# A change to a kernel

A Trainium2 kernel in raw Bass. Each change is traced through the code before it is run; then its result is given, and at the end why.

## The inputs

From the reference program:

~~~python
kernel_name = 'mk_early_fusion_embed_d4_tok_img256_r4_62a28f'
~~~

The reference program's inputs, by name, type and shape:

~~~text
x: float32 [4, 64, 64, 1]
x_txt: int32 [4, 512]
L0_tok_p_w: float32 [32, 3]
L0_tok_p_b: float32 [32]
L0_tok_fw: float32 [4, 2, 32, 32, 12, 12, 2]
L0_tok_w1_w: float32 [4, 32, 32]
L0_tok_w1_b: float32 [4, 32]
L0_tok_w2_w: float32 [4, 32, 32]
L0_tok_w2_b: float32 [4, 32]
L0_tok_q1_w: float32 [4, 32]
L0_tok_q1_b: float32 [4]
L0_tok_q2_w: float32 [1, 4]
L0_tok_q2_b: float32 [1]
L0_txt_turns: float32 [50257, 4]
L0_txt_poly_coeffs: float32 [4, 5, 64]
L0_attn_ln1_g: float32 [64]
L0_attn_ln1_b: float32 [64]
L0_attn_qkv_w: float32 [64, 192]
L0_attn_qkv_b: float32 [192]
L0_attn_bias_table: float32 [1023]
L0_attn_scale: float32 []
L0_attn_proj_w: float32 [64, 64]
L0_attn_proj_b: float32 [64]
L0_attn_ln2_g: float32 [64]
L0_attn_ln2_b: float32 [64]
L0_ffn_hl_w: float32 [4, 16, 64]
L0_ffn_hl_b: float32 [4, 16]
L0_ffn_wq: float32 [4, 4, 16, 16]
L0_ffn_wk: float32 [4, 16, 16]
L0_ffn_wv: float32 [4, 16, 16]
L0_ffn_gate_w: float32 [4, 4, 64]
L0_ffn_gate_b: float32 [4, 4]
L0_ffn_ln_g: float32 [16]
L0_ffn_ln_b: float32 [16]
L0_ffn_fc1_w: float32 [16, 16]
L0_ffn_fc1_b: float32 [16]
L0_ffn_fc2_w: float32 [16, 16]
L0_ffn_fc2_b: float32 [16]
L0_ffn_fnorm_g: float32 [16]
L0_ffn_fnorm_b: float32 [16]
L0_ffn_fgate_w: float32 [4, 64]
L1_attn_qkv_w: float32 [64, 192]
L1_attn_qkv_b: float32 [192]
L1_attn_proj_w: float32 [64, 64]
L1_attn_proj_b: float32 [64]
L1_attn_ln1_g: float32 [64]
L1_attn_ln1_b: float32 [64]
L1_attn_w1: float32 [64, 256]
L1_attn_b1: float32 [256]
L1_attn_w2: float32 [256, 64]
L1_attn_b2: float32 [64]
L1_attn_ln2_g: float32 [64]
L1_attn_ln2_b: float32 [64]
L1_ffn_ln1_w: float32 [64]
L1_ffn_ln2_w: float32 [64]
L1_ffn_wq: float32 [64, 64]
L1_ffn_wk: float32 [32, 64]
L1_ffn_wv: float32 [32, 64]
L1_ffn_wo: float32 [64, 64]
L1_ffn_router_w: float32 [8, 64]
L1_ffn_w1: float32 [8, 170, 64]
L1_ffn_w2: float32 [8, 64, 170]
L1_ffn_w3: float32 [8, 170, 64]
L2_attn_Wq: float32 [64, 64]
L2_attn_Wk: float32 [64, 64]
L2_attn_Wv: float32 [64, 64]
L2_attn_Wo: float32 [64, 64]
L2_ffn_Wg: float32 [64, 8]
L2_ffn_bg: float32 [8]
L2_ffn_W1: float32 [8, 64, 128]
L2_ffn_b1: float32 [8, 128]
L2_ffn_W2: float32 [8, 128, 64]
L2_ffn_b2: float32 [8, 64]
L3_attn_Wq: float32 [64, 64]
L3_attn_bq: float32 [64]
L3_attn_Wk: float32 [64, 64]
L3_attn_bk: float32 [64]
L3_attn_Wv: float32 [64, 64]
L3_attn_bv: float32 [64]
L3_ffn_gamma: float32 [64]
L3_ffn_beta: float32 [64]
L3_ffn_Wr: float32 [64, 8]
L3_ffn_br: float32 [8]
L3_ffn_W1: float32 [8, 64, 128]
L3_ffn_b1: float32 [8, 128]
L3_ffn_W2: float32 [8, 128, 64]
L3_ffn_b2: float32 [8, 64]
~~~

## The kernel

This version passes the check below. Parts that the changes do not touch are left out, as marked.

~~~python
from contextlib import ExitStack
import numpy as np
import concourse.bass as bass
from concourse import mybir
ALU = mybir.AluOpType
ACT = mybir.ActivationFunctionType
AX = mybir.AxisListType
F32 = mybir.dt.float32
BF16 = mybir.dt.bfloat16
I32 = mybir.dt.int32
U32 = mybir.dt.uint32
B, S, Q, T, D = 4, 576, 96, 6, 64
IMG, TXT = 64, 512
C, G, KX, KY, HALF = 32, 64, 24, 12, 288
NEG = -1.0e30
# ... lines 16 to 19 left out
        self.eng, self.sem, self.n = eng, sem, 0
# ... lines 21 to 24 left out
def wide(ap, shape):
    return ap.to_broadcast(shape)
# ... lines 27 to 29 left out
    for _ in range(4):
# ... lines 31 to 56 left out
def halves(ap):
    return ap.rearrange("p (c n) -> p c n", c=2)
class Attention:
    def __init__(self, nc, st, name, ps, maps, dv, causal, q_of, k_of, v_of, out_of, mask=None, strip=None):
        self.ps, self.maps, self.dv, self.causal = ps, maps, dv, causal
        self.q_of, self.k_of, self.v_of, self.out_of, self.mask, self.strip = q_of, k_of, v_of, out_of, mask, strip
        sb = lambda n, shape: st.enter_context(nc.sbuf_tensor(f"{name}_{n}", shape, F32))
        self.probs = sb("probs", [Q, 2, S])
        self.probs_t = sb("probs_t", [Q, 2, T, Q])
        self.neg_max = sb("neg_max", [Q, 4])
# ... lines 67 to 73 left out
        self.units = [(t, m) for t in range(T) for m in range(maps)]
# ... lines 75 to 81 left out
        turned = self.ps[0:Q, 4:6, :].rearrange("p b (k n) -> p (b k) n", n=128)
# ... lines 83 to 123 left out
    def vector(self, dve, link):
        n = len(self.units)
        turned = self.ps[0:Q, 4:6, :].rearrange("p b (k n) -> p (b k) n", n=128)
        for step in range(n + 2):
# ... lines 128 to 150 left out
            if step >= 2 and self.units[step - 2][1] == self.maps - 1:
# ... lines 152 to 156 left out
                prod = self.ps[0:Q, 6 + t % 2, 0:self.maps * self.dv].rearrange("p (m d) -> p m d", m=self.maps)
# ... lines 158 to 164 left out
class SplitAttention:
    def __init__(self, nc, st, name, ps, groups, members, ident, mask, mask_t, v1, out_of):
        self.ps, self.G, self.E, self.M = ps, groups, members, groups * members
        self.ident, self.mask, self.mask_t, self.v1, self.out_of = ident, mask, mask_t, v1, out_of
        sb = lambda n, shape, dt=F32: st.enter_context(nc.sbuf_tensor(f"{name}_{n}", shape, dt))
# ... lines 170 to 173 left out
        self.kT = sb("kT", [99, self.G, S], BF16)
        self.probs_t = sb("probs_t", [Q, 2, self.E, Q])
        self.neg_max = sb("neg_max", [Q, 2, self.M])
# ... lines 177 to 204 left out
    def copy_stacks(self, eng, copy, parity, done):
        for i, load in enumerate(self.loads):
# ... lines 207 to 210 left out
            if load[0] == "k":
                dst, n = self.kT[0:96, :, Q * t:Q * t + Q], self.G
            else:
                m = load[2] * self.per_bank
                dst, n = self.qT[0:96, m:m + self.per_bank, Q * t:Q * t + Q], self.per_bank
            copy(dst, self.bank16(i % 8, slice(0, 96), n)).then_inc(done, 1)
    def tensor_stacks(self, pe):
        for i, load in enumerate(self.loads):
# ... lines 219 to 223 left out
            if load[0] == "k":
                src, n = self.k_stack[:, t, :, :], self.G
            else:
                m = load[2] * self.per_bank
                src, n = self.q_stack[:, t, m:m + self.per_bank, :], self.per_bank
            dst = self.bank16(i % 8, slice(0, 96), n)
# ... lines 230 to 234 left out
    def tensor(self, pe):
        self.tensor_stacks(pe)
        M, E, G = self.M, self.E, self.G
        def scores(t, m):
# ... lines 239 to 244 left out
            dst = self.ps[0:Q, b:b + 2, :].rearrange("p b n -> p (b n)")
# ... lines 246 to 254 left out
        def turn_max(t):
            pe.wait_ge(self.parts_ready, t + 1)
            for r in range(self.rounds):
                dst = self.bank16(2 * r, slice(96, 99), self.per_bank)
# ... lines 259 to 261 left out
        def turned_scores(j):
# ... lines 263 to 267 left out
            dst = self.ps[0:Q, 4 + j % 2, 0:E * Q].rearrange("p (e n) -> p e n", e=E)
# ... lines 269 to 274 left out
        def product(j):
# ... lines 276 to 283 left out
            mm.then_inc(self.product_ready, 1)
# ... lines 285 to 303 left out
    def scalar(self, act):
        self.copy_stacks(act, act.copy, 1, self.stack_copied_s)
        j = 0
        for t in range(T):
# ... lines 308 to 312 left out
            for _ in range(self.G * (t + 1)):
                act.wait_ge(self.turned_ready, j + 1)
                if j >= 2:
                    act.wait_ge(self.product_ready, j - 1)
                act.activation(self.probs_t[:, j % 2, :, :],
                               self.ps[0:Q, 4 + j % 2, 0:self.E * Q].rearrange("p (e n) -> p e n", e=self.E),
                               ACT.Exp).then_inc(self.probs_ready, 1)
                j += 1
    def vector(self, dve, link):
        M = self.M
        self.copy_stacks(dve, dve.tensor_copy, 0, self.stack_copied_v)
        def finish(t):
            dve.wait_ge(self.product_ready, self.G * (t + 1) * (t + 2) // 2)
            prod = self.ps[0:Q, 6 + t % 2, 0:17 * M].rearrange("p (m d) -> p m d", m=M)
# ... lines 327 to 329 left out
            dve.sem_inc(self.out_ready, 1)
        for t in range(T):
            for m in range(M):
# ... lines 333 to 335 left out
                dve.tensor_reduce(self.neg_max[:, t % 2, m:m + 1], s, AX.X, ALU.max, negate=True).then_inc(self.max_ready, 1)
# ... lines 337 to 339 left out
            dve.sem_inc(self.parts_ready, 1)
# ... lines 341 to 343 left out
def build(nc, a, out, upto=99):
    ctx = ExitStack()
    with ctx:
        def sb(name, shape, dt=F32):
            return ctx.enter_context(nc.sbuf_tensor(name, shape, dt))
        ps = ctx.enter_context(nc.psum_tensor("ps", [128, 8, 512], F32))
        h_in = nc.dram_tensor("h_tokens", (B, S, D), F32, kind="Internal").ap()
        h_mid = nc.dram_tensor("h_after_attention", (B, S, D), F32, kind="Internal").ap()
        sx_all = nc.dram_tensor("head_inputs", (B, S, D), F32, kind="Internal").ap()
        ident = sb("ident", [128, 128])
        causal = sb("causal", [Q, Q])
        keep = sb("keep", [Q, Q])
# ... lines 356 to 361 stand in the diff
        ones = sb("ones", [1, Q])
        att_scale = sb("att_scale", [Q, 1])
        strip = sb("strip", [Q, S + S - Q])
        rows = {}
# ... lines 366 to 374 left out
                        ("l1a_qkv", 192), ("l1a_proj", 64), ("l1a_w1", 256), ("l3a_qkv", 192)):
            w[n] = sb("w_" + n, [D + 1, cols])
        for n, shape in (("l0f_qkv", [D, 384]),
                         ("l0f_gate", [128, 2, 8]), ("l0f_fgate", [D, 4]),
# ... lines 379 to 385 stand in the diff
            w[n] = sb("w_" + n, shape)
        h = sb("h", [Q, T, D])
        x = sb("x", [Q, T, D])
        y = sb("y", [Q, T, D])
        sq = sb("sq", [Q, T, D])
        st = sb("st", [Q, 4, 24])
        xT = sb("xT", [D + 1, S])
        yT = sb("yT", [D + 1, S])
        resid = sb("resid", [Q, T, D])
        previous = []
        class Stage:
            def __init__(self, name):
                self.name, self.st, self.sems = name, ExitStack(), []
            def sb(self, name, shape, dt=F32):
                return self.st.enter_context(nc.sbuf_tensor(f"{self.name}_{name}", shape, dt))
            def sem(self, name):
                s = ctx.enter_context(nc.semaphore(f"{self.name}_{name}"))
                self.sems.append(s)
                return s
# ... lines 405 to 422 left out
        def two(b, p):
            return ps[0:p, b:b + 2, 0:HALF]
        def tiles(b, width=D):
            return ps[0:Q, b, 0:T * width].rearrange("p (t n) -> p t n", t=T)
        def turn(pe, b, src, width=D):
            for t in range(T):
                mm = pe.transpose(ps[0:width, b + t // 3, Q * (t % 3):Q * (t % 3) + Q], src[:, t, :], ident[0:Q, 0:Q])
            return mm
        def by_feature(pe, b, weight, src):
            for c in range(2):
                mm = pe.matmul(ps[0:weight.shape[1], b + c, 0:HALF], weight, src[:, HALF * c:HALF * c + HALF],
                               start=True, stop=True)
            return mm
        def by_token(pe, b, src, weight):
            n = weight.shape[1]
            for t in range(T):
                mm = pe.matmul(ps[0:Q, b, n * t:n * t + n], src[:, Q * t:Q * t + Q], weight, start=True, stop=True)
            return mm
# ... lines 441 to 445 left out
        def softmax_last(dve, link, e, st):
            p, g, n = e.shape
            total = st[0:p, 0, 0:g]
# ... lines 449 to 455 left out
        def heads(t):
            return t[:, :, :].rearrange("p t (n d) -> p (t n) d", n=4)
        def layer0_ffn(b):
            with Stage("l0f") as sg:
                loaded, tensor_done, vector_done, scalar_done, vchain = (
                    sg.sem(n) for n in ("h_loaded", "tensor_step", "vector_step", "scalar_step", "vector_chain"))
                qk = sg.sb("qk", [Q, T, 20, 16])
                v1 = sg.sb("v1", [Q, T, 4, 17])
                live = sg.sb("live", [Q, T, D])
                ao = sg.sb("ao", [Q, T, 16, 16])
# ... lines 466 to 478 left out
                def _(dve):
# ... lines 480 to 503 left out
                    turned = ps[:, 0:3, :].rearrange("p b (k n) -> p (b k) n", n=128)[:, :, 0:Q]
# ... lines 505 to 552 left out
                def _(pe):
# ... lines 554 to 566 left out
                    for i in range(12):
                        src = ao[:, i // 2, 8 * (i % 2):8 * (i % 2) + 8, :].rearrange("p m d -> p (m d)")
# ... lines 569 to 587 left out
        def layer1_attention():
            with Stage("l1a") as sg:
                tensor_done, vector_done, scalar_done, vchain = (
                    sg.sem(n) for n in ("tensor_step", "vector_step", "scalar_step", "vector_chain"))
                qk = sg.sb("qk", [Q, T, 2, D])
                v1 = sg.sb("v1", [Q, T, D + 1])
                qT = sg.sb("qT", [D, S])
                kT = sg.sb("kT", [D, S])
# ... lines 596 to 676 left out
                def _(pe):
# ... lines 678 to 711 left out
                    for t in range(T):
                        dst = ps[0:Q, 6, D * t:D * t + D]
# ... lines 714 to 724 left out
        def layer1_ffn():
            with Stage("l1f") as sg:
# ... lines 727 to 737 left out
                kT = sg.sb("kT", [128, S])
                ao = sg.sb("ao", [Q, T, D])
# ... lines 740 to 754 left out
                units = [(e, c, n) for e in range(8) for c in range(2) for n in range(2)]
# ... lines 756 to 759 left out
                def _(dve):
# ... lines 761 to 769 left out
                    flat = ps[0:Q, 2:4, :].rearrange("p b n -> p (b n)")[:, 0:768]
# ... lines 771 to 801 left out
                    dve.sem_inc(vector_done, 1)
# ... lines 803 to 805 left out
                    total = st[:, 0, 0:T]
# ... lines 807 to 816 left out
                    for u, (e, c, n) in enumerate(units):
# ... lines 818 to 820 left out
                        dve.tensor_tensor(hidden[:, e % 2, c, HALF * n:HALF * n + HALF], silu[:, u % 2, :],
                                          ps[0:HP, 2 + u % 2, 0:HALF], ALU.mult).then_inc(hidden_ready, 1)
# ... lines 823 to 827 left out
                def _(act):
                    att.scalar(act)
                    act.wait_ge(vector_done, 9)
                    act.activation(probs[:, :, :], probs[:, :, :], ACT.Exp).then_inc(scalar_done, 1)
                    for u in range(len(units)):
# ... lines 833 to 835 left out
                        act.activation(silu[:, u % 2, :], ps[0:HP, u % 2, 0:HALF], ACT.Silu).then_inc(silu_ready, 1)
                @block.tensor
                def _(pe):
                    pe.wait_ge(vector_done, 1)
                    turn(pe, 0, y).then_inc(tensor_done, 1)
# ... lines 841 to 846 left out
                    turn(pe, 0, qp[:, :, :, :].rearrange("p t n d -> p t (n d)"), 128).then_inc(tensor_done, 1)
                    turn(pe, 4, kp[:, :, :, :].rearrange("p t n d -> p t (n d)"), 128).then_inc(tensor_done, 1)
# ... lines 849 to 851 left out
                    turn(pe, 0, ao).then_inc(tensor_done, 1)
                    pe.wait_ge(vector_done, 6)
                    by_token(pe, 2, yT[0:D, :], w["l1f_wo"][:, :]).then_inc(tensor_done, 1)
                    pe.wait_ge(vector_done, 7)
                    turn(pe, 4, y).then_inc(tensor_done, 1)
                    pe.wait_ge(vector_done, 8)
                    by_token(pe, 6, yT[0:D, :], w["l1f_router"][:, :]).then_inc(tensor_done, 1)
# ... lines 859 to 867 left out
                    for u, (e, c, n) in enumerate(units):
                        if u >= 2:
                            pe.wait_ge(hidden_ready, u - 1)
                        for bank, m in ((u % 2, "l1f_w1"), (2 + u % 2, "l1f_w3")):
                            mm = pe.matmul(ps[0:HP, bank, 0:HALF], w[m][:, e, HP * c:HP * c + HP],
                                           yT[0:D, HALF * n:HALF * n + HALF], start=True, stop=True)
                        mm.then_inc(up_ready, 1)
                        if c == n == 1 and e >= 1:
# ... lines 876 to 922 stand in the diff
                @block.vector
                def _(dve):
                    link = Chain(dve, vchain)
                    layer_norm(dve, link, x[:, :, :], h[:, :, :], sq[:, :, :], st, 1e-5)
# ... lines 927 to 1032 stand in the diff
                    sg.sem(n) for n in ("tensor_step", "vector_step", "scalar_step", "vector_chain"))
                qT = sg.sb("qT", [D, S])
                kT = sg.sb("kT", [D, S])
                v = sg.sb("v", [Q, T, D])
                o = sg.sb("o", [Q, T, D])
                att = Attention(nc, sg.st, "l3a_att", ps, 1, D, False,
                                lambda m, t: qT[:, Q * t:Q * t + Q], lambda m, s, e: kT[:, s:e],
# ... lines 1040 to 1046 left out
                def _(dve):
                    link = Chain(dve, vchain)
                    layer_norm(dve, link, x[:, :, :], h[:, :, :], sq[:, :, :], st, 1e-5)
                    dve.sem_inc(vector_done, 1)
                    dve.wait_ge(tensor_done, 1)
                    dve.tensor_copy(halves(xT[0:D, :]), two(0, D)).then_inc(vector_done, 1)
                    dve.wait_ge(tensor_done, 3)
                    dve.tensor_copy(halves(kT[:, :]), two(4, D)).then_inc(vector_done, 1)
# ... lines 1055 to 1058 left out
                def _(act):
                    act.wait_ge(tensor_done, 2)
                    act.mul(halves(qT[:, :]), two(2, D), 0.125).then_inc(scalar_done, 1)
                    act.wait_ge(tensor_done, 4)
                    act.copy(v[:, :, :], tiles(6)).then_inc(scalar_done, 1)
                    att.scalar(act)
                @block.tensor
                def _(pe):
                    pe.wait_ge(vector_done, 1)
                    turn(pe, 0, x).then_inc(tensor_done, 1)
                    pe.wait_ge(vector_done, 2)
                    by_feature(pe, 2, w["l3a_qkv"][:, 0:64], xT).then_inc(tensor_done, 1)
                    by_feature(pe, 4, w["l3a_qkv"][:, 64:128], xT).then_inc(tensor_done, 1)
                    by_token(pe, 6, xT, w["l3a_qkv"][:, 128:192]).then_inc(tensor_done, 1)
# ... lines 1073 to 1075 left out
        def moe_layer(name, bias_row, router, w1, b1, w2, b2, soft):
            with Stage(name) as sg:
                tensor_done, vector_done, scalar_done, vchain = (
                    sg.sem(n) for n in ("tensor_step", "vector_step", "scalar_step", "vector_chain"))
                up_ready, hidden_ready, down_ready, added = (
                    sg.sem(n) for n in ("up_ready", "hidden_ready", "down_ready", "added"))
# ... lines 1082 to 1096 left out
                def _(dve):
# ... lines 1098 to 1102 left out
                    dve.sem_inc(vector_done, 1)
                    dve.wait_ge(tensor_done, 1)
                    dve.tensor_copy(halves(xT[0:D, :]), two(0, D)).then_inc(vector_done, 1)
# ... lines 1106 to 1137 left out
                def _(act):
# ... lines 1139 to 1141 left out
                    for u in range(16):
# ... lines 1143 to 1146 left out
                        act.activation(hidden[:, e % 2, HALF * n:HALF * n + HALF], ps[:, n, 0:HALF], ACT.Gelu,
                                       bias=b1[:, e:e + 1]).then_inc(hidden_ready, 1)
                @block.tensor
                def _(pe):
# ... lines 1151 to 1154 left out
                    def down(e):
# ... lines 1156 to 1158 left out
                        by_token(pe, 4 + e % 2, hidden[:, e % 2, :], w2[:, e, :]).then_inc(down_ready, 1)
# ... lines 1160 to 1169 left out
                    turn(pe, 2, share, 8).then_inc(tensor_done, 1)
                    pe.wait_ge(vector_done, 5)
                    by_token(pe, 7, shareT, b2[:, :]).then_inc(tensor_done, 1)
        def row1(ap, n, p=Q):
            return wide(ap.rearrange("(a n) -> a n", a=1), [p, n])
        with Stage("load") as sg:
            loaded = sg.sem("loaded")
            zeroed = sg.sem("zeroed")
            tables_loaded = sg.sem("tables_loaded")
# ... lines 1179 to 1181 left out
            def _(dve):
# ... lines 1183 to 1185 left out
                dve.memset(xT[D:D + 1, :], 1.0).then_inc(zeroed, 1)
# ... lines 1187 to 1192 left out
            def _(sp):
                def load(dst, src):
                    sp.dma_start(dst, src).then_inc(loaded, 16)
                    count[0] += 16
                for dst, src in ((ident, "c_ident"), (causal, "c_causal"), (keep, "c_keep")):
                    sp.dma_start(dst[:, :], a[src]).then_inc(tables_loaded, 16)
# ... lines 1199 to 1211 left out
                def with_bias(n, weight, bias):
                    load(w[n][0:D, :], weight)
                    load(w[n][D:D + 1, :], bias.rearrange("(a n) -> a n", a=1))
# ... lines 1215 to 1220 left out
                for j, n in enumerate("qkv"):
# ... lines 1222 to 1225 left out
                load(w["l1f_qkv"][:, 0:64], a["l1_wqT"])
                load(w["l1f_qkv"][:, 64:96], a["l1_wkT"])
                load(w["l1f_qkv"][:, 96:128], a["l1_wvT"])
                load(w["l1f_wo"][:, :], a["l1_woT"])
                load(w["l1f_router"][:, :], a["l1_routerT"])
# ... lines 1231 to 1238 stand in the diff
                    load(w[f"l{l}f_w1"][:, :, :], a[f"L{l}_ffn_W1"].rearrange("e d h -> d e h"))
                    load(w[f"l{l}f_w2"][:, :, :], a[f"L{l}_ffn_W2"].rearrange("e h d -> h e d"))
                    load(w[f"l{l}f_b2"][:, :], a[f"L{l}_ffn_b2"])
                    load(w[f"l{l}f_b1"][:, :], a[f"l{l}_b1T"])
                sp.wait_ge(zeroed, 7)
# ... lines 1244 to 1260 left out
        with nc.Fori(0, B) as b:
            with Stage("l0a") as sg:
                loaded = sg.sem("h_loaded")
                tensor_done = sg.sem("tensor_step")
                vector_done = sg.sem("vector_step")
                scalar_done = sg.sem("scalar_step")
                vchain = sg.sem("vector_chain")
                stored = sg.sem("stored")
                qT = sg.sb("qT", [D, S])
                kT = sg.sb("kT", [D, S])
# ... lines 1271 to 1288 left out
                def _(dve):
# ... lines 1290 to 1297 left out
                    dve.tensor_copy(halves(xT[0:D, :]), two(0, D)).then_inc(vector_done, 1)
                    dve.wait_ge(tensor_done, 3)
                    dve.tensor_copy(halves(kT[:, :]), two(4, D)).then_inc(vector_done, 1)
# ... lines 1301 to 1303 left out
                    dve.tensor_copy(halves(yT[0:D, :]), two(0, D)).then_inc(vector_done, 1)
# ... lines 1305 to 1310 left out
                    dve.sem_inc(vector_done, 2)
                    layer_norm(dve, link, x[:, :, :], h[:, :, :], sq[:, :, :], st, 1e-5)
                    dve.sem_inc(vector_done, 1)
# ... lines 1314 to 1391 left out
def fourier(nc, a, ps, ident, h_in, Stage, clear_previous, end_of_pass):
    NX = G // 2
    with ExitStack() as keepers:
        def sb(name, shape, dt=F32):
            return keepers.enter_context(nc.sbuf_tensor("fno_" + name, shape, dt))
# ... lines 1397 to 1467 left out
        with nc.Fori(0, 4) as layer:
            with Stage("fno") as sg:
# ... lines 1470 to 1589 left out
                def _(dve):
# ... lines 1591 to 1599 left out
                    for g in range(4):
                        for b in range(B):
                            for k in range(2):
                                src = ps[C * b:C * b + C, k, 0:288].rearrange("p (y c k) -> p y c k", y=6, c=2)
                                ins = dve.tensor_copy(modes[C * g:C * g + C, b, 6 * k:6 * k + 6, :, :],
# ... lines 1605 to 1607 left out
                    flat = modes[:, :, :, :, :].rearrange("p b y c k -> p (b y) c k")
# ... lines 1609 to 1611 left out
                    for j3 in range(2):
                        dve.wait_ge(did["mix"], j3 + 1)
                        for g in range(4):
                            k0 = 6 * g + 3 * j3
                            for b in range(B):
                                src = ps[C * g:C * g + C, 2 * g + j3, 0:288].rearrange("p (j y c b) -> p j (y c) b", j=3, y=KY, c=2)
                                dst = mixed[:, b, :, :, k0:k0 + 3].rearrange("p y c j -> p j (y c)")
                                ins = dve.tensor_copy(dst, src[:, :, :, b])
# ... lines 1620 to 1629 left out
                    for k in range(8):
                        dve.wait_ge(did["conv2"], k + 1)
                        part = field[:, 4 * k:4 * k + 4, :]
# ... lines 1633 to 1635 left out
        with Stage("img") as sg:
            turned, copied, read, acted, done, fin = (sg.sem(n) for n in
# ... lines 1638 to 1677 left out
def text(nc, a, ps, ident, h_in, Stage, clear_previous):
    N = 16
    with Stage("txt") as sg:
# ... lines 1681 to 1690 left out
        loaded, gathered, ready, turned, copied, made, stored, vchain, emb_done = (sg.sem(n) for n in (
# ... lines 1692 to 1710 left out
        def _(dve):
            link = Chain(dve, vchain)
            dve.wait_ge(gathered, 16 * N)
            flat = lambda t: t[:, :, :].rearrange("p n t -> p (n t)")
# ... lines 1715 to 1725 left out
            for d in range(2, 5):
                ins = dve.tensor_tensor(pw[:, :, d], pw[:, :, d - 1], flat(whole), ALU.mult)
                link(ins)
            dve.sem_inc(ready, 1)
            for k in range(4):
                dve.wait_ge(turned, k + 1)
# ... lines 1732 to 1736 left out
        def _(pe):
            pe.wait_ge(ready, 1)
            for n in range(N):
                mm = pe.transpose(ps[0:20, n // 4, 128 * (n % 4):128 * (n % 4) + 128],
                                  powers[:, n, :, :].rearrange("p t d -> p (t d)"), ident[:, :])
                if n % 4 == 3:
                    mm.then_inc(turned, 1)
# ... lines 1744 to 1747 left out
                               start=True, stop=True)
                if n % 8 == 7:
                    mm.then_inc(made, 1)
def tables():
    f = np.float32
# ... lines 1753 to 1758 stand in the diff
    fr = np.outer(np.arange(S, dtype=f), inv)
    t["c_cos"] = np.ascontiguousarray(np.cos(fr).astype(f).reshape(T, Q, 8).transpose(1, 0, 2))
    t["c_sin"] = np.ascontiguousarray(np.sin(fr).astype(f).reshape(T, Q, 8).transpose(1, 0, 2))
    xs = np.arange(G)
    ky = np.arange(KY)
    kx = np.concatenate([np.arange(12), np.arange(G - 12, G)])
    ty = 2 * np.pi * ((xs[:, None] * ky[None, :]) % G) / G
    tx = 2 * np.pi * ((xs[:, None] * kx[None, :]) % G) / G
    yf = np.zeros((2, G, 2, KY, 2))
    for p in range(2):
        yf[p, :, p, :, 0], yf[p, :, p, :, 1] = np.cos(ty), -np.sin(ty)
    t["c_y_fwd"] = yf.reshape(128, 48).astype(f)
    xf = np.zeros((2, G, 2, KX))
    xf[0, :, 0], xf[0, :, 1], xf[1, :, 0], xf[1, :, 1] = np.cos(tx), -np.sin(tx), np.sin(tx), np.cos(tx)
    t["c_x_fwd"] = (xf.reshape(128, 48) / G).astype(f)
    xi = np.zeros((2, KX, 2, G))
# ... lines 1775 to 1784 left out
def layouts(v):
    o = dict(v)
    c = np.ascontiguousarray
    idx = np.clip(np.arange(Q)[:, None] * 0 + (np.arange(S + S - Q)[None, :] - np.arange(Q)[:, None]) - (S - Q) + S - 1,
                  0, v["L0_attn_bias_table"].shape[0] - 1)
    o["bias_strip"] = c(v["L0_attn_bias_table"][idx])
    o["hl_wT"] = c(v["L0_ffn_hl_w"].reshape(64, 64).T)
# ... lines 1792 to 1795 left out
    o["l0_fc1T"] = c(v["L0_ffn_fc1_w"].T)
    o["l0_fc2T"] = c(v["L0_ffn_fc2_w"].T)
    o["l0_fgateT"] = c(v["L0_ffn_fgate_w"].T)
    for n, s in (("l1_wqT", "wq"), ("l1_wkT", "wk"), ("l1_wvT", "wv"), ("l1_woT", "wo"), ("l1_routerT", "router_w")):
        o[n] = c(v["L1_ffn_" + s].T)
# ... lines 1801 to 1808 stand in the diff
    o["w1_T"] = c(v["L0_tok_w1_w"].transpose(0, 2, 1))
    o["w2_T"] = c(v["L0_tok_w2_w"].transpose(0, 2, 1))
    o["q1_T"] = c(v["L0_tok_q1_w"].T)
    o["q2_T"] = c(v["L0_tok_q2_w"].T)
    used = ("bias_table", "hl_w", "ffn_wq", "ffn_wk", "ffn_wv", "ffn_wo", "gate_w", "fc1_w", "fc2_w", "router_w",
# ... lines 1814 to 1816 left out
def prepare(nc, inputs, upto=99):
    arrays = {}
    args = {}
    for name, x in {**layouts({k: np.asarray(x) for k, x in inputs.items()}), **tables()}.items():
        if x.ndim == 0:
            x = x.reshape(1)
        arrays["in_" + name] = np.ascontiguousarray(x)
# ... lines 1824 to 1834 left out
~~~

## The check

Each version is built for the chip and then run in the instruction-level simulator with its race detector on. The run must end, and the outputs must be finite and agree with the reference within bounds. A version can fail by a data race, a semaphore race, a deadlock, NaN or inf, wrong values, a read of memory that it has not written, or a refusal by the build. The simulator fills memory that was never written with NaN and refuses most reads of bytes that still belong to an earlier tile.

## Change 1, to the kernel above

~~~diff
--- before.py
+++ after.py
@@ -356,6 +356,7 @@
         ident16 = sb("ident16", [Q, Q], BF16)
         mask16 = sb("mask16", [Q, Q], BF16)
         mask16_t = sb("mask16_t", [Q, Q], BF16)
+        causal32 = sb("causal32", [128, 32])
         iota8 = sb("iota8", [Q, 8])
         cos_t = sb("cos_t", [Q, T, 8])
         sin_t = sb("sin_t", [Q, T, 8])
@@ -379,7 +380,7 @@
                          ("l1a_w2", [128, 2, 64]), ("l1a_b2", [1, 64]),
                          ("l1f_qkv", [D, 128]), ("l1f_wo", [D, 64]), ("l1f_router", [D, 8]),
                          ("l1f_w1", [D, 8, HID]), ("l1f_w3", [D, 8, HID]), ("l1f_w2", [HP, 8, 2, D]),
-                         ("l2a_q", [D, 64]), ("l2a_k", [D, 64]), ("l2a_v", [D, 64]), ("l2a_o", [D, 64]),
+                         ("l2a_q", [D, 64]), ("l2a_k", [D, 64]), ("l2a_v", [16, 4, D]), ("l2a_o", [16, 4, D]),
                          ("l2f_g", [D, 8]), ("l2f_w1", [D, 8, 128]), ("l2f_w2", [128, 8, D]), ("l2f_b2", [8, D]),
                          ("l3f_r", [D, 8]), ("l3f_w1", [D, 8, 128]), ("l3f_w2", [128, 8, D]), ("l3f_b2", [8, D]),
                          ("l2f_b1", [128, 8]), ("l3f_b1", [128, 8])):
@@ -876,47 +877,34 @@
                             down(e - 1)
                     down(7)
         def layer2_attention():
+            H, R = 4, D // 2
+            NT = S // R
+            KC = (S + 127) // 128
+            COLS = 6 * R
             with Stage("l2a") as sg:
                 tensor_done, vector_done, scalar_done, vchain = (
                     sg.sem(n) for n in ("tensor_step", "vector_step", "scalar_step", "vector_chain"))
-                spread, spread_copied, best_ready, exp_ready, weights_ready, turned, turned_copied, product_ready = (
-                    sg.sem(n) for n in ("spread", "spread_copied", "best_ready", "exp_ready", "weights_ready", "turned",
-                                        "turned_copied", "product_ready"))
-                q = sg.sb("q", [Q, T, D])
+                pick_ready, folded, spread, spread_copied, paired, best_ready, exp_ready, total_ready, diagonal_ready, turned, \
+                    turned_copied, product_ready = (sg.sem(n) for n in (
+                        "pick_ready", "folded", "spread", "spread_copied", "paired_passes", "best_ready", "exp_ready", "total_ready",
+                        "diagonal_ready", "turned", "turned_copied", "product_ready"))
+                q = sg.sb("q", [128, NT, 16])
                 kT = sg.sb("kT", [D, S])
-                v = sg.sb("v", [Q, T, D])
-                keys = sg.sb("keys", [Q, 2, 16, S])
-                score = sg.sb("score", [Q, 2, S])
-                taken = sg.sb("taken", [Q, 2, S])
-                weight = sg.sb("weight", [Q, 2, S])
-                weightT = sg.sb("weightT", [Q, 2, T, Q])
-                best = sg.sb("best", [Q, 2, 8])
-                neg_max = sg.sb("neg_max", [Q, 2])
-                total = sg.sb("total", [Q, T, 4])
-                ao = sg.sb("ao", [Q, T, D])
+                wvo = sg.sb("wvo", [D, H, D])
+                vo = sg.sb("vo", [128, KC, H, D])
+                pick = sg.sb("pick", [D, 16, H, R])
+                keys = sg.sb("keys", [128, 16, S])
+                score = sg.sb("score", [128, 4, S])
+                taken = sg.sb("taken", [128, 2, S])
+                weight = sg.sb("weight", [128, 4, S])
+                diagonal = sg.sb("diagonal", [128, 2, 128])
+                weightT = sg.sb("weightT", [128, 2, KC, 128])
+                best = sg.sb("best", [128, 4, 8])
+                neg_max = sg.sb("neg_max", [128, 4])
+                total = sg.sb("total", [128, 4])
                 block = sg.block()
-                units = [(n, t) for n in range(4) for t in range(T)]
-                turned_ps = ps[0:Q, 4:6, :].rearrange("p b (k n) -> p (b k) n", n=128)
-                def copy_turned(act, i):
-                    act.wait_ge(turned, i + 1)
-                    if i >= 2:
-                        act.wait_ge(product_ready, i - 1)
-                    k = units[i][1] + 1
-                    act.copy(weightT[:, i % 2, 0:k, :], turned_ps[:, 0:k, 0:Q]).then_inc(turned_copied, 1)
-                def turn_weights(pe, i):
-                    n, t = units[i]
-                    pe.wait_ge(weights_ready, i + 1)
-                    if i >= 1:
-                        pe.wait_ge(turned_copied, i)
-                    for k in range(t + 1):
-                        mm = pe.transpose(turned_ps[:, k, 0:Q], weight[:, i % 2, Q * k:Q * k + Q], ident[0:Q, 0:Q])
-                    mm.then_inc(turned, 1)
-                    pe.wait_ge(turned_copied, i + 1)
-                    col = D * t + 16 * n
-                    for k in range(t + 1):
-                        mm = pe.matmul(ps[0:Q, 7, col:col + 16], weightT[:, i % 2, k, :], v[:, k, 16 * n:16 * n + 16],
-                                       start=(k == 0), stop=(k == t))
-                    mm.then_inc(product_ready, 1)
+                pairs = [(t, t + 1) for t in range(0, NT, 2)]
+                rows_of = lambda k, t: min(128, R * (t + 1) - 128 * k)
                 @block.sync
                 def _(sp):
                     clear_previous(sp, sg.sems)
@@ -927,106 +915,185 @@
                     dve.sem_inc(vector_done, 1)
                     dve.wait_ge(tensor_done, 1)
                     dve.tensor_copy(halves(xT[0:D, :]), two(0, D)).then_inc(vector_done, 1)
-                    dve.wait_ge(tensor_done, 2)
-                    dve.tensor_copy(q[:, :, :], tiles(6)).then_inc(vector_done, 1)
+                    dve.wait_ge(tensor_done, 3)
+                    dve.tensor_copy(q[:, :, :].rearrange("p t d -> p (t d)"), ps[:, 6, 0:16 * NT]).then_inc(vector_done, 1)
                     dve.wait_ge(vector_done, 3)
-                    def weigh(i):
-                        n, t = units[i]
-                        dve.wait_ge(exp_ready, i + 1)
-                        e = weight[:, i % 2, 0:Q * (t + 1)]
-                        dve.scalar_tensor_tensor(e, taken[:, i % 2, 0:Q * (t + 1)], 2 * NEG, e, ALU.is_le, ALU.mult,
-                                                 accum_out=total[:, t, n:n + 1]).then_inc(weights_ready, 1)
-                    for i, (n, t) in enumerate(units):
-                        L = Q * (t + 1)
-                        s = score[:, i % 2, 0:L]
-                        if i >= 2:
-                            dve.wait_ge(exp_ready, i - 1)
-                        if t == 0:
-                            dve.wait_ge(spread_copied, 16 * n + 16)
-                        link(dve.tensor_scalar(s, keys[:, n % 2, 0, 0:L], q[:, t, 16 * n:16 * n + 1], None, ALU.add))
+                    issued = [0]
+                    def alternate(ins):
+                        ins.then_inc(paired, 1)
+                        issued[0] += 1
+                        if issued[0] >= 2:
+                            dve.wait_ge(paired, issued[0] - 1)
+                    def weigh(t):
+                        dve.wait_ge(exp_ready, t + 1)
+                        e = weight[:, t % 4, 0:R * (t + 1)]
+                        link(dve.scalar_tensor_tensor(e, taken[:, t % 2, 0:R * (t + 1)], 2 * NEG, e, ALU.is_le, ALU.mult,
+                                                      accum_out=total[:, t % 4:t % 4 + 1]))
+                        dve.reciprocal(total[:, t % 4:t % 4 + 1], total[:, t % 4:t % 4 + 1]).then_inc(total_ready, 1)
+                    for p, pair in enumerate(pairs):
+                        part = lambda buf, t: buf[:, t % 4, 0:R * (t + 1)]
+                        dve.wait_ge(spread_copied, 8 * -(-R * (pair[1] + 1) // COLS))
+                        if p >= 2:
+                            dve.wait_ge(exp_ready, pair[1] - 3)
+                        for t in pair:
+                            alternate(dve.tensor_scalar(part(score, t), keys[:, 0, 0:R * (t + 1)], q[:, t, 0:1], None, ALU.add))
                         for d in range(1, 16):
-                            link(dve.scalar_tensor_tensor(s, keys[:, n % 2, d, 0:L], q[:, t, 16 * n + d:16 * n + d + 1], s,
-                                                          ALU.add, ALU.max))
-                        link(dve.tensor_tensor(s[:, Q * t:L], s[:, Q * t:L], causal[:, :], ALU.add))
-                        link(dve.max(best[:, i % 2, :], s))
-                        link(dve.tensor_scalar(neg_max[:, i % 2:i % 2 + 1], best[:, i % 2, 0:1], -1.0, None, ALU.mult))
-                        if i >= 2:
-                            dve.wait_ge(weights_ready, i - 1)
-                        dve.match_replace(taken[:, i % 2, 0:L], best[:, i % 2, :], s, 3 * NEG).then_inc(best_ready, 1)
-                        if i >= 1:
-                            weigh(i - 1)
-                    weigh(len(units) - 1)
-                    dve.wait_ge(weights_ready, len(units))
-                    dve.wait_ge(product_ready, len(units))
-                    flat = total[:, :, :].rearrange("p t n -> p (t n)")
-                    link(dve.reciprocal(flat, flat))
-                    prod = ps[0:Q, 7, 0:384].rearrange("p (g d) -> p g d", d=16)
-                    dve.tensor_tensor(heads(ao), prod, wide(flat.unsqueeze(2), [Q, 24, 16]), ALU.mult).then_inc(vector_done, 1)
-                    dve.wait_ge(tensor_done, 5)
-                    dve.tensor_copy(halves(xT[0:D, :]), two(0, D)).then_inc(vector_done, 1)
-                    dve.wait_ge(tensor_done, 6)
-                    link(dve.tensor_tensor(h[:, :, :], h[:, :, :], tiles(2), ALU.add))
+                            for t in pair:
+                                alternate(dve.scalar_tensor_tensor(part(score, t), keys[:, d, 0:R * (t + 1)], q[:, t, d:d + 1],
+                                                                   part(score, t), ALU.add, ALU.max))
+                        for t in pair:
+                            diag = score[:, t % 4, R * t:R * t + R]
+                            alternate(dve.tensor_tensor(diag, diag, causal32[:, :], ALU.add))
+                        for t in pair:
+                            alternate(dve.max(best[:, t % 4, :], part(score, t)))
+                        for t in pair:
+                            alternate(dve.tensor_scalar(neg_max[:, t % 4:t % 4 + 1], best[:, t % 4, 0:1], -1.0, None, ALU.mult))
+                        dve.wait_ge(paired, issued[0])
+                        dve.sem_inc(best_ready, 2)
+                        if p >= 1:
+                            for t in pairs[p - 1]:
+                                weigh(t)
+                            dve.wait_ge(total_ready, pair[0])
+                        for t in pair:
+                            alternate(dve.match_replace(taken[:, t % 2, 0:R * (t + 1)], best[:, t % 4, :], part(score, t), 3 * NEG))
+                    dve.wait_ge(paired, issued[0])
+                    for t in pairs[-1]:
+                        weigh(t)
+                    dve.wait_ge(product_ready, NT)
+                    link(dve.tensor_tensor(h[:, :, :], h[:, :, :], tiles(7), ALU.add))
                 @block.scalar
                 def _(act):
-                    act.wait_ge(tensor_done, 3)
-                    act.copy(halves(kT[:, :]), two(4, D)).then_inc(scalar_done, 1)
+                    act.copy(pick[:, :, :, :], wide(ident[0:D, 0:D].rearrange("p (n d) -> p d n", n=H).unsqueeze(3),
+                                                    [D, 16, H, R])).then_inc(pick_ready, 1)
+                    act.wait_ge(folded, 1)
+                    act.copy(wvo[:, :, :].rearrange("p n o -> p (n o)"), ps[0:D, 4, 0:H * D]).then_inc(scalar_done, 1)
+                    act.wait_ge(tensor_done, 2)
+                    act.copy(halves(kT[:, :]), two(2, D)).then_inc(scalar_done, 1)
                     act.wait_ge(tensor_done, 4)
-                    act.copy(v[:, :, :], tiles(3)).then_inc(scalar_done, 1)
-                    def spread_out(r):
-                        n = r // 16
-                        if r % 16 == 0 and n >= 2:
-                            act.wait_ge(best_ready, T * (n - 1))
-                        act.wait_ge(spread, r + 1)
-                        act.copy(halves(keys[:, n % 2, r % 16, :]), two(2 * (r % 2), Q)).then_inc(spread_copied, 1)
-                    for r in range(16):
-                        spread_out(r)
-                    r = 16
-                    for i, (n, t) in enumerate(units):
-                        for _ in range(3 if n < 3 else 0):
-                            if r < 16 * (n + 2):
-                                spread_out(r)
-                                r += 1
-                        L = Q * (t + 1)
-                        act.wait_ge(best_ready, i + 1)
-                        if i >= 2:
-                            act.wait_ge(turned, i - 1)
-                        act.activation(weight[:, i % 2, 0:L], score[:, i % 2, 0:L], ACT.Exp,
-                                       bias=neg_max[:, i % 2:i % 2 + 1]).then_inc(exp_ready, 1)
-                        if i >= 1:
-                            copy_turned(act, i - 1)
-                    copy_turned(act, len(units) - 1)
+                    flat = vo[:, :, :, :].rearrange("p k n o -> p (k n o)")
+                    act.copy(flat[:, 0:1024], ps[:, 4:6, :].rearrange("p b n -> p (b n)")).then_inc(scalar_done, 1)
+                    act.copy(flat[0:S - 512, 1024:1280], ps[0:S - 512, 7, 0:256]).then_inc(scalar_done, 1)
+                    def spread_out(s):
+                        act.wait_ge(spread, s + 1)
+                        c, d = s // 8, 2 * (s % 8)
+                        act.copy(keys[:, d:d + 2, COLS * c:COLS * c + COLS],
+                                 ps[:, s % 2, 0:2 * COLS].rearrange("p (d n) -> p d n", d=2)).then_inc(spread_copied, 1)
+                    def diagonal_out(t):
+                        act.wait_ge(total_ready, t + 1)
+                        if t >= 2:
+                            act.wait_ge(turned, t - 1)
+                        act.activation(diagonal[:, t % 2, :], ident[:, :], ACT.Copy,
+                                       scale=total[:, t % 4:t % 4 + 1]).then_inc(diagonal_ready, 1)
+                    def turned_out(t):
+                        act.wait_ge(turned, t + 1)
+                        if t >= 2:
+                            act.wait_ge(product_ready, t - 1)
+                        full, b = R * (t + 1) // 128, 2 + 2 * (t % 2)
+                        src = ps[:, b:b + 2, :].rearrange("p b (k n) -> p (b k) n", n=128)
+                        if full:
+                            act.copy(weightT[:, t % 2, 0:full, :], src[:, 0:full, :]).then_inc(turned_copied, 1)
+                        else:
+                            act.sem_inc(turned_copied, 1)
+                        if R * (t + 1) % 128:
+                            r = rows_of(full, t)
+                            act.copy(weightT[0:r, t % 2, full, :], src[0:r, full, :]).then_inc(turned_copied, 1)
+                        else:
+                            act.sem_inc(turned_copied, 1)
+                    for s in range(8):
+                        spread_out(s)
+                    s = 8
+                    for p, pair in enumerate(pairs):
+                        for _ in range(3 if s < 24 else 0):
+                            if s < 24:
+                                spread_out(s)
+                                s += 1
+                        for t in pair:
+                            act.wait_ge(best_ready, t - t % 2 + 2)
+                            if t >= 4:
+                                act.wait_ge(turned, t - 3)
+                            act.activation(weight[:, t % 4, 0:R * (t + 1)], score[:, t % 4, 0:R * (t + 1)], ACT.Exp,
+                                           bias=neg_max[:, t % 4:t % 4 + 1]).then_inc(exp_ready, 1)
+                        if p >= 1:
+                            for t in pairs[p - 1]:
+                                diagonal_out(t)
+                                turned_out(t)
+                    for t in pairs[-1]:
+                        diagonal_out(t)
+                        turned_out(t)
                 @block.tensor
                 def _(pe):
+                    for n in range(H):
+                        mm = pe.matmul(ps[0:D, 4, D * n:D * n + D], w["l2a_v"][:, n, :], w["l2a_o"][:, n, :], start=True, stop=True)
+                    mm.then_inc(folded, 1)
                     pe.wait_ge(vector_done, 1)
                     turn(pe, 0, x).then_inc(tensor_done, 1)
                     pe.wait_ge(vector_done, 2)
                     xf = xT[0:D, :]
-                    by_token(pe, 6, xf, w["l2a_q"][:, :]).then_inc(tensor_done, 1)
-                    by_feature(pe, 4, w["l2a_k"][:, :], xf).then_inc(tensor_done, 1)
-                    by_token(pe, 3, xf, w["l2a_v"][:, :]).then_inc(tensor_done, 1)
+                    by_feature(pe, 2, w["l2a_k"][:, :], xf).then_inc(tensor_done, 1)
+                    for t in range(NT):
+                        for n in range(H):
+                            mm = pe.matmul(ps[R * n:R * n + R, 6, 16 * t:16 * t + 16], xf[:, R * t:R * t + R],
+                                           w["l2a_q"][:, 16 * n:16 * n + 16], start=True, stop=True)
+                    mm.then_inc(tensor_done, 1)
+                    pe.wait_ge(scalar_done, 1)
+                    for k in range(KC):
+                        n = min(128, S - 128 * k)
+                        dst = ps[0:n, 4 + k // 2, 256 * (k % 2):256 * (k % 2) + 256] if k < 4 else ps[0:n, 7, 0:256]
+                        mm = pe.matmul(dst, xf[:, 128 * k:128 * k + n], wvo[:, :, :], start=True, stop=True)
+                    mm.then_inc(tensor_done, 1)
                     pe.wait_ge(scalar_done, 2)
-                    def spread_in(r):
-                        if r >= 2:
-                            pe.wait_ge(spread_copied, r - 1)
-                        for c in range(2):
-                            mm = pe.matmul(ps[0:Q, 2 * (r % 2) + c, 0:HALF], wide(ident[0:D, r:r + 1], [D, Q]),
-                                           kT[:, HALF * c:HALF * c + HALF], start=True, stop=True)
+                    pe.wait_ge(pick_ready, 1)
+                    def spread_in(s):
+                        if s >= 2:
+                            pe.wait_ge(spread_copied, s - 1)
+                        c = s // 8
+                        for j in range(2):
+                            d = 2 * (s % 8) + j
+                            mm = pe.matmul(ps[:, s % 2, COLS * j:COLS * j + COLS],
+                                           pick[:, d, :, :].rearrange("p n i -> p (n i)"),
+                                           kT[:, COLS * c:COLS * c + COLS], start=True, stop=True)
                         mm.then_inc(spread, 1)
-                    for r in range(16):
-                        spread_in(r)
-                    r = 16
-                    for i, (n, t) in enumerate(units):
-                        for _ in range(3 if n < 3 else 0):
-                            if r < 16 * (n + 2):
-                                spread_in(r)
-                                r += 1
-                        if i >= 1:
-                            turn_weights(pe, i - 1)
-                    turn_weights(pe, len(units) - 1)
-                    pe.wait_ge(vector_done, 4)
-                    turn(pe, 0, ao).then_inc(tensor_done, 1)
-                    pe.wait_ge(vector_done, 5)
-                    by_token(pe, 2, xf, w["l2a_o"][:, :]).then_inc(tensor_done, 1)
+                    def turn_weights(t):
+                        pe.wait_ge(diagonal_ready, t + 1)
+                        if t == 0:
+                            pe.wait_ge(scalar_done, 4)
+                        if t >= 2:
+                            pe.wait_ge(turned_copied, 2 * t - 2)
+                        b = 2 + 2 * (t % 2)
+                        dst = ps[:, b:b + 2, :].rearrange("p b (k n) -> p (b k) n", n=128)
+                        chunks = range(-(-R * (t + 1) // 128))
+                        for k in chunks:
+                            r = rows_of(k, t)
+                            mm = pe.matmul(dst[0:r, k, :], weight[:, t % 4, 128 * k:128 * k + r], diagonal[:, t % 2, :],
+                                           start=True, stop=True)
+                        mm.then_inc(turned, 1)
+                    def products(t):
+                        pe.wait_ge(turned_copied, 2 * t + 2)
+                        chunks = range(-(-R * (t + 1) // 128))
+                        out = ps[R * (t % 3):R * (t % 3) + R, 7, D * (t // 3):D * (t // 3) + D]
+                        for k in chunks:
+                            for n in range(H):
+                                r = rows_of(k, t)
+                                mm = pe.matmul(out, weightT[0:r, t % 2, k, R * n:R * n + R], vo[0:r, k, n, :],
+                                               start=(k == n == 0), stop=(k == chunks[-1] and n == H - 1))
+                        mm.then_inc(product_ready, 1)
+                    for s in range(8):
+                        spread_in(s)
+                    s = 8
+                    for p, pair in enumerate(pairs):
+                        for _ in range(3):
+                            if s < 24:
+                                spread_in(s)
+                                s += 1
+                        if p >= 1:
+                            for t in pairs[p - 1]:
+                                turn_weights(t)
+                            for t in pairs[p - 1]:
+                                products(t)
+                    for t in pairs[-1]:
+                        turn_weights(t)
+                    for t in pairs[-1]:
+                        products(t)
         def layer3_attention():
             with Stage("l3a") as sg:
                 tensor_done, vector_done, scalar_done, vchain = (
@@ -1231,8 +1298,11 @@
                 load(w["l1f_w1"][:, :, :], a["l1_w1T"])
                 load(w["l1f_w3"][:, :, :], a["l1_w3T"])
                 load(w["l1f_w2"][:, :, :, :], a["l1_w2T"].rearrange("e (c p) n -> p e c n", p=HP))
-                for n in "qkvo":
+                for n in "qk":
                     load(w["l2a_" + n][:, :], a["l2_w%sT" % n])
+                for n in "vo":
+                    load(w["l2a_" + n][:, :, :], a["l2_w%s_heads" % n])
+                load(causal32[:, :], a["c_causal32"])
                 load(w["l2f_g"][:, :], a["L2_ffn_Wg"])
                 load(w["l3f_r"][:, :], a["L3_ffn_Wr"])
                 for l in "23":
@@ -1753,6 +1823,7 @@
     t = {"c_ident": np.eye(128, dtype=f)}
     r = np.arange(Q)
     t["c_causal"] = np.where(r[None, :] > r[:, None], f(NEG), f(0)).astype(f)
+    t["c_causal32"] = np.tile(t["c_causal"][0:32, 0:32], (4, 1))
     t["c_keep"] = (r[None, :] >= r[:, None]).astype(f)
     t["c_iota8"] = np.tile(np.arange(8, dtype=f), (Q, 1))
     inv = 1.0 / 10000.0 ** (np.arange(0, 16, 2, dtype=f) / 16)
@@ -1801,8 +1872,10 @@
     o["l1_w1T"] = c(v["L1_ffn_w1"].transpose(2, 0, 1))
     o["l1_w3T"] = c(v["L1_ffn_w3"].transpose(2, 0, 1))
     o["l1_w2T"] = c(v["L1_ffn_w2"].transpose(0, 2, 1))
-    for n in "qkvo":
+    for n in "qk":
         o["l2_w%sT" % n] = c(v["L2_attn_W" + n].T)
+    o["l2_wv_heads"] = c(v["L2_attn_Wv"].reshape(4, 16, D).transpose(1, 0, 2))
+    o["l2_wo_heads"] = c(v["L2_attn_Wo"].T.reshape(4, 16, D).transpose(1, 0, 2))
     o["l2_b1T"] = c(v["L2_ffn_b1"].T)
     o["l3_b1T"] = c(v["L3_ffn_b1"].T)
     o["p_wT"] = c(v["L0_tok_p_w"].T)
~~~

### Trace

1. Hunks, in order.
 - New table `causal32` [128, 32].
 - `l2a_v` and `l2a_o` become [16, 4, D].
 - `layer2_attention` is rebuilt: NT = 18 query tiles of 32 tokens, partitions = 4 heads × 32 rows, nine pairs. Buffers are `q`, `kT`, `pick`, `wvo`, `vo`, `keys`, `score`/`weight`/`best`/`total`/`neg_max` (4 slots), and `taken`/`diagonal`/`weightT` (2 slots). Twelve semaphores replace eight.
 - Banks: 0–1 x transpose and spread; 2–3 kT; 4 fold; 4, 5, 7 `vo`; 6 q; 2–5 turned weights; 7 products.
 - Loads change for "qk", "vo" and `causal32`; the tables and layouts gain their sources.

2. Sources of the new names. `t["c_causal32"]` is the top-left 32×32 of the causal table tiled four times, so row 32n+i has NEG where j > i. `l2_wv_heads[e,n,d]` = Wv[16n+e, d] and `l2_wo_heads[e,n,o]` = Wo[o, 16n+e]. All three are loaded through `load`, which adds to `count`. The filter after `used` is left out, so nothing is concluded from it.

3. Fold algebra. `w["l2a_v"][:, n, :]` is lhsT [16, 64], giving wvo[d, n, o] = Σ_e Wv[16n+e,d]·Wo[o,16n+e]. Then `vo` = x·wvo is each head's value already projected, so summing heads gives the attention output. The normalisation enters through `diagonal`, so the algebra agrees.

4. Start of the stage. PE writes bank 4 and ACT writes `pick` with no wait inside the stage. Could the previous stage still own that memory? `sg.block()` is left out. Every DVE body starts `layer_norm` into shared `x` with no wait, which also needs stages to be separated. Nothing printed shows an overlap.

5. Setup semaphores.
 - tensor_done: 1 x transpose, 2 kT (banks 2–3), 3 q (bank 6), 4 `vo`.
 - scalar_done: 1 `wvo`, 2 `kT`, 3 and 4 `vo`.
 - vector_done: 1, 2, 3.
 - PE rewrites bank 4 for `vo` after `pe.wait_ge(scalar_done, 1)`. DVE reads q after tensor_done 3 while PE goes on into banks 4, 5, 7, which differ from 6.
 - ACT reads `ps[:, 4:6, :]` in full: k = 0..3 fill 4 × 256 columns on 128 partitions. The last chunk covers 64 rows of bank 7, and ACT copies `flat[0:64, 1024:1280]`.
 Every byte read was written.

6. Operand shapes. q goes to `ps[R * n:R * n + R, 6, ...]`, starting at 0/32/64/96, the column-tile positions the Trainium skill's TensorE page gives. `pick` is a copy with a zero-step last dimension: pick[p, d, n, i] = ident[p, 16n+d]. Its 128 columns select kT row 16n+d for partition 32n+i, which matches q's layout. `wvo[:, :, :]` is a moving operand of 4×64 = 256 elements against a 256-column output; contiguous, counts equal. Whether the builder asks for equal rank is not shown. SBUF: `keys` shrinks from 73728 to 36864 bytes per partition. `pick` (8192), `vo` (5120), `wvo` (1024) and `diagonal` (1024) plus doubled `score` and `weight` add less than that. Global growth is about 1.7 KB.

7. Spread. Call s uses bank s%2 and waits `spread_copied` ≥ s−1, so the copy of s−2 is done. PE and ACT both issue 8, then 11, 14, 17, 20, 23, 24 by pairs 0..5. DVE needs 8·ceil(32(t1+1)/192):
 - pairs 0–2 need 8;
 - pair 3 (256 columns) needs 16, and ACT has issued 17 by pair 2;
 - pair 6 (448 columns) needs 24, and ACT has issued 24 by pair 5.
 No starvation. ACT writes columns 192–383 while DVE reads 0–191; the access patterns are disjoint.

8. DVE chain. After op i, `alternate` waits `paired` ≥ i−1, so op i+1 sees op i−1 finished. Ops alternate t, t+1, so each tile's previous op is always two back. First trip: `tensor_scalar` t=0, then t=1 and wait 1, then d=1 on t=0. Does `max` see the causal add? Causal(1) is issued, causal(0) is waited; max(0) is issued, causal(1) is waited. Closed. `dve.wait_ge(paired, issued[0])` precedes `dve.sem_inc(best_ready, 2)`, so the sequencer-only increment cannot outrun `neg_max`.

9. Slot reuse, tile t against t−4. `score` and `neg_max` at pair p wait `exp_ready` ≥ pair[1]−3, for t=8,9 the value 6, so exps 0..5 are done. `weight[t%4]`: ACT waits `turned` ≥ t−3, so turn(t−4) is read. `total[t%4]`: weigh(t) waits `exp_ready` t+1; that exp waited turned(t−4), which needed diagonal(t−4), the reader of the old total. `taken[t%2]`: `dve.wait_ge(total_ready, pair[0])` stands before `match_replace`. All four closed.

10. weigh. The `link` separates the accumulating op from the reciprocal, which increments `total_ready`. The total contains the maximum's exp = 1, so the reciprocal is finite. Masked scores near −1e30 exceed 2·NEG, while replaced entries are 3·NEG, so `is_le` keeps only the top eight. Early rows may pick NEG entries, whose exp is 0. Tile 0 has 32 columns, enough for eight maxima.

11. `turned_copied`. Could `act.sem_inc(turned_copied, 1)` satisfy a PE wait early? The Trainium skill's PSUM page warns that a sequencer increment may fire before an earlier engine instruction completes. For t=0: `sem_inc` +1, copy +1; products(0) waits 2. The next increment, sem_inc(1), follows `act.wait_ge(turned, 2)`. turn(1) needs `diagonal_ready` 2, from an activation queued behind copy(0) on ACT, which that page calls strict FIFO. So copy(0) has incremented first. For t=3: full copy +1 and `sem_inc` +1 in either order; the wait for 8 needs both. At t=17: full=4, r=64, two copies, wait 36. Even thresholds always need both increments of their tile.

12. Two-slot buffers. `diagonal[t%2]` waits `turned` ≥ t−1; `weightT[t%2]` waits `product_ready` ≥ t−1; turned banks wait `turned_copied` ≥ 2t−2. Turn(0) waits `scalar_done` 4, covering banks 4, 5 and 7. ACT reads one bank pair while PE writes the other or bank 7.

13. Cycle test. In pair p ACT spreads, exps pair p, then handles diagonals of p−1. DVE raises `best_ready` for p before weigh(p−1), whose exps ran one ACT trip earlier. PE turns t, t+1, then products. ACT's turned_out(t+1) needs products(t−1), from an earlier PE trip. Exp at t=4 needs turned 1, done in trip 1. The last pair is drained after the loops by all three engines. No cycle.

14. Products. Tile t writes partitions 32(t%3), columns 64(t//3) of bank 7, which is token 32t+i in `tiles(7)`. The groups run one after another, so a later `start` clears only finished groups' bits, as the Trainium skill's PSUM page allows. K is `rows_of`: 32, 64, 96 or 128, at most 64 for chunk 4. DVE adds into `h` after `product_ready` 18.

15. Weighing: no fault was found. The riskiest access is `weightT` read in products under the mixed `sem_inc`/copy count, closed by `act.wait_ge(turned, t + 1)` behind the diagonal chain. What remains open is the builder's view of the 3-D `wvo` operand, the semaphore total and the left-out filter. The forecast is a pass.

Verdict before the run: it passes the check (chance of passing: 79 in 100).

### Result

The version passed the check.

## Why change 1 passed

A near version failed with a semaphore race:

~~~text
SemaphoreRace: DVE (I-6158) waits for semaphore $203 l2a_tensor_step >= 1, which can be met by PE (I-7241) (incremented it to 1) and also by PE (I-7242) (incremented it to 2): on hardware the wait may pass after either.
~~~

From that version to this one:

~~~diff
--- before.py
+++ after.py
@@ -885,7 +885,7 @@
                 tensor_done, vector_done, scalar_done, vchain = (
                     sg.sem(n) for n in ("tensor_step", "vector_step", "scalar_step", "vector_chain"))
-                pick_ready, spread, spread_copied, paired, best_ready, exp_ready, total_ready, diagonal_ready, turned, \
+                pick_ready, folded, spread, spread_copied, paired, best_ready, exp_ready, total_ready, diagonal_ready, turned, \
                     turned_copied, product_ready = (sg.sem(n) for n in (
-                        "pick_ready", "spread", "spread_copied", "paired_passes", "best_ready", "exp_ready", "total_ready",
+                        "pick_ready", "folded", "spread", "spread_copied", "paired_passes", "best_ready", "exp_ready", "total_ready",
                         "diagonal_ready", "turned", "turned_copied", "product_ready"))
                 q = sg.sb("q", [128, NT, 16])
@@ -916,5 +916,5 @@
                     dve.wait_ge(tensor_done, 1)
                     dve.tensor_copy(halves(xT[0:D, :]), two(0, D)).then_inc(vector_done, 1)
-                    dve.wait_ge(tensor_done, 4)
+                    dve.wait_ge(tensor_done, 3)
                     dve.tensor_copy(q[:, :, :].rearrange("p t d -> p (t d)"), ps[:, 6, 0:16 * NT]).then_inc(vector_done, 1)
                     dve.wait_ge(vector_done, 3)
@@ -966,9 +966,9 @@
                     act.copy(pick[:, :, :, :], wide(ident[0:D, 0:D].rearrange("p (n d) -> p d n", n=H).unsqueeze(3),
                                                     [D, 16, H, R])).then_inc(pick_ready, 1)
+                    act.wait_ge(folded, 1)
+                    act.copy(wvo[:, :, :].rearrange("p n o -> p (n o)"), ps[0:D, 4, 0:H * D]).then_inc(scalar_done, 1)
                     act.wait_ge(tensor_done, 2)
-                    act.copy(wvo[:, :, :].rearrange("p n o -> p (n o)"), ps[0:D, 4, 0:H * D]).then_inc(scalar_done, 1)
-                    act.wait_ge(tensor_done, 3)
                     act.copy(halves(kT[:, :]), two(2, D)).then_inc(scalar_done, 1)
-                    act.wait_ge(tensor_done, 5)
+                    act.wait_ge(tensor_done, 4)
                     flat = vo[:, :, :, :].rearrange("p k n o -> p (k n o)")
                     act.copy(flat[:, 0:1024], ps[:, 4:6, :].rearrange("p b n -> p (b n)")).then_inc(scalar_done, 1)
@@ -1025,7 +1025,7 @@
                     for n in range(H):
                         mm = pe.matmul(ps[0:D, 4, D * n:D * n + D], w["l2a_v"][:, n, :], w["l2a_o"][:, n, :], start=True, stop=True)
+                    mm.then_inc(folded, 1)
                     pe.wait_ge(vector_done, 1)
                     turn(pe, 0, x).then_inc(tensor_done, 1)
-                    pe.sem_inc(tensor_done, 1)
                     pe.wait_ge(vector_done, 2)
                     xf = xT[0:D, :]
~~~

The place that broke in the near version was `tensor_done`. In the near version `turn(pe, 0, x).then_inc(tensor_done, 1)` was followed at once by `pe.sem_inc(tensor_done, 1)`, while DVE waits for 1 before copying `two(0, D)`. The message says that the wait can be met by I-7241 (to 1) or by I-7242 (to 2); by the printed order of the increments these are the last transpose and the `sem_inc`. The rule comes from the Trainium skill's PSUM page: a sequencer increment waits only for dispatch of earlier instructions, not their completion. So the `sem_inc` could raise 0 to 1 while the transposes still write banks 0 and 1.

The passing version signals the fold with `mm.then_inc(folded, 1)` on its own semaphore, and ACT waits on that before copying `wvo`. `tensor_done` is then raised only by TensorE transposes and matmuls, which the skill says complete in program order: 1 for x, 2 for kT, 3 for q, 4 for `vo`. The waits in DVE and ACT were renumbered to match.

`turned_copied` still mixes `act.sem_inc` with copy increments. Every PE threshold on it is even and needs both increments of its tile, and the next tile's increments follow `act.wait_ge(turned, t + 1)`, which depends on a later ACT activation.

On a chip. No chip run of this version is shown, and a pass in the simulator leaves that open.

The trace in hindsight. The forecast was right. Step 4 overstates one thing: it says that every DVE body starts `layer_norm` into `x` with no wait, but the one in `text` starts with `dve.wait_ge(gathered, 16 * N)`. Step 11 came nearest to the deciding rule: it set a sequencer-only increment against an engine's completion increment, but on `turned_copied`. Step 5 listed the four `tensor_done` counts correctly without asking which kind of instruction raises each, and without naming the separate `folded` semaphore as the protection. Step 4 rested on the left-out `sg.block()`, and step 2 left the left-out filter open. The result settles, for the build and simulator, the doubts in steps 6 and 15: the 3-D `wvo` operand, the semaphore total and the filter.

To carry over. When a change adds a step to a counted semaphore, check for each wait on it that no bare `sem_inc` which the wait does not count can overtake a completion increment which it does count; the wait would then pass early.
